# A change to a kernel

A Trainium2 kernel in raw Bass. Each change is traced through the code before it is run; then its result is given, and at the end why.

## The inputs

From the reference program:

~~~python
kernel_name = 'mk_perceiver_d2_seqx_r2_5acb4f'
~~~

The reference program's inputs, by name, type and shape:

~~~text
x: float32 [32, 32, 512]
ctx_1024: float32 [32, 257, 512]
L0_xattn_Wq: float32 [512, 512]
L0_xattn_bq: float32 [512]
L0_xattn_Wk: float32 [512, 512]
L0_xattn_bk: float32 [512]
L0_xattn_Wv: float32 [512, 512]
L0_xattn_bv: float32 [512]
L0_xattn_Wo: float32 [512, 512]
L0_xattn_bo: float32 [512]
L0_attn_Wq: float32 [512, 512]
L0_attn_Wk: float32 [512, 512]
L0_attn_Wv: float32 [512, 512]
L0_attn_gate_w: float32 [512, 512]
L0_attn_gate_b: float32 [512]
L0_attn_p_w: float32 [512, 512]
L0_attn_p_b: float32 [512]
L0_attn_out_w: float32 [512, 512]
L0_attn_out_b: float32 [512]
L0_attn_clock_w: float32 [512, 16]
L0_attn_clock_b: float32 [16]
L0_attn_ln1_g: float32 [512]
L0_attn_ln1_b: float32 [512]
L0_attn_ln2_g: float32 [512]
L0_attn_ln2_b: float32 [512]
L0_attn_mlp_w1: float32 [512, 2048]
L0_attn_mlp_b1: float32 [2048]
L0_attn_mlp_w2: float32 [2048, 512]
L0_attn_mlp_b2: float32 [512]
L0_ffn_Wg: float32 [512, 2048]
L0_ffn_bg: float32 [2048]
L0_ffn_Wu: float32 [512, 2048]
L0_ffn_bu: float32 [2048]
L0_ffn_Wd: float32 [2048, 512]
L0_ffn_bd: float32 [512]
L0_ffn_Wq: float32 [512, 512]
L0_ffn_keys: float32 [4, 64, 2, 64]
L0_ffn_down_embed: float32 [2048, 512]
L0_ffn_up_embed: float32 [2048, 512]
L1_xattn_ln_g: float32 [512]
L1_xattn_ln_b: float32 [512]
L1_xattn_Wq: float32 [512, 1024]
L1_xattn_Wkv: float32 [512, 2048]
L1_xattn_Wm: float32 [512, 1024]
L1_xattn_Wo: float32 [1024, 512]
L1_xattn_bo: float32 [512]
L1_attn_A: float32 [128]
L1_attn_Wb: float32 [512, 128]
L1_attn_bb: float32 [128]
L1_attn_Wc: float32 [128, 512]
L1_attn_bc: float32 [512]
L1_attn_Wd: float32 [512, 512]
L1_attn_bd: float32 [512]
L1_attn_Wdelta: float32 [512, 128]
L1_attn_bdelta: float32 [128]
L1_ffn_fast_b: float32 [16, 16]
L1_ffn_w_fc: float32 [2048, 512]
L1_ffn_w_proj: float32 [512, 2048]
L1_ffn_u: float32 [2048, 16]
L1_ffn_v: float32 [16, 512]
L1_ffn_gate: float32 []
~~~

## The kernel

This version passes the check below. Parts that the changes do not touch are left out, as marked.

~~~python
import numpy as np
import concourse.bass as bass
from concourse import mybir
from contextlib import ExitStack
B, L, D = 32, 32, 512
N = B * L
M = 257
KT_ = D // 128
TT = N // 128
C2 = N // 512
F = 2048
NQ = F // 512
# ... lines 13 to 15 left out
INNER = HD1 * H1
CT = 256
NCH, CB = N // CT, CT // L
OT1 = INNER // 128
PAIRS = B // 2
GROUPS = [(w, half) for w in ("dk", "dv", "dq") for half in range(2)]
EARLY = 4
EPS = 1e-5
def constant_tables():
# ... lines 25 to 30 left out
    base = np.where(np.arange(32)[None, :] < 17, np.cos(ang), np.sin(ang))
# ... lines 32 to 37 left out
    rot = np.zeros((128, 128))
# ... lines 39 to 63 left out
TABLE_AT, at = {}, 0
for _k, _v in TABLES.items():
    TABLE_AT[_k] = (at, _v.shape[1])
    at += _v.shape[1]
TABLE_COLS = at
# ... lines 69 to 73 left out
COLUMN_AT, at = {}, 0
for _k, _n in COLUMNS:
    COLUMN_AT[_k] = at
    at += _n
COLUMN_COLS = at
def perceiver(nc, dram, out):
# ... lines 80 to 85 left out
    with ctx:
        def sb(name, shape, dt=f32):
            return ctx.enter_context(nc.sbuf_tensor(name, shape, dt))
        def sem(name):
            return ctx.enter_context(nc.semaphore(name))
        consts = sb("consts", [128, TABLE_COLS])
        cols = sb("cols", [128, COLUMN_COLS])
        def tab(name, rows=128):
            a, n = TABLE_AT[name]
            return consts[0:rows, a:a + n]
        def col(name, i=0, rows=128):
            a = COLUMN_AT[name] + i
            return cols[0:rows, a:a + 1]
        XT = sb("XT", [128, 4, N])
        small = sb("small", [128, 64])
        moments = sb("moments", [128, 96])
        f32r = mybir.dt.float32r
        PIECES = 8
        with ExitStack() as until_last:
            def shared(name, shape):
                return until_last.enter_context(nc.sbuf_tensor(name, shape, f32))
            Y = shared("Y", [128, 4, N])
            XN = shared("XN", [128, 4, N])
            H = shared("H", [128, 2, 4, N])
            arena = shared("arena", [128, 6, 4, 512])
            RN = 17640
            R = shared("R", [128, RN])
        def over(n):
            until_last.enter_context(nc.sbuf_tensor(f"skip{len(skips)}", [128, n], f32))
            skips.append(n)
        skips = []
        with ExitStack() as until_last:
            def part(name, shape):
                return until_last.enter_context(nc.sbuf_tensor(name, shape, f32r))
# ... lines 120 to 126 left out
        with ExitStack() as until_last:
            def shared_r(name, shape):
                return until_last.enter_context(nc.sbuf_tensor(name, shape, f32r))
            over(10240)
            ctl = shared_r("ctl", [128, 4, 2, 256])
            wmh = shared_r("wmh", [128, 2, 4, 512])
            over(2 * 2048)
            dp_high = shared_r("dp_high", [128, 4, 4, 128])
            dp_low = shared_r("dp_low", [128, 4, 4, 128])
            wml = shared_r("wml", [128, 2, 4, 512])
            over(10304)
# ... lines 138 to 144 stand in the diff
        def region(spec, base=R, limit=RN):
            got, at = {}, 0
            for name, shape in spec:
                n = int(np.prod(shape))
                ap = base[:, at:at + n]
                if len(shape) == 2:
                    ap = ap.rearrange("p (a b) -> p a b", a=shape[0])
                elif len(shape) == 3:
                    ap = ap.rearrange("p (a b c) -> p a b c", a=shape[0], b=shape[1])
                got[name] = ap
                at += n
            assert at <= limit, (at, limit)
            return got
        banks = [ctx.enter_context(nc.psum_tensor(f"bank{i}", [128, 512], f32)) for i in range(8)]
        act_bank_full, act_bank_free = sem("act_bank_full"), sem("act_bank_free")
        dve_bank_full, dve_bank_free = sem("dve_bank_full"), sem("dve_bank_free")
        slot_full = [sem(f"slot_full{i}") for i in range(6)]
# ... lines 162 to 164 left out
        stage_done = sem("stage_done")
        act_step, dve_step, pool_step = sem("act_step"), sem("dve_step"), sem("pool_step")
        in_consts, in_xT, in_xtm, in_ctx32 = sem("in_consts"), sem("in_xT"), sem("in_xtm"), sem("in_ctx32")
        in_small = sem("in_small")
# ... lines 169 to 172 left out
                                                         sem("mt_ready"), sem("m_zero"))
        n_var, n_std = sem("n_var"), sem("n_std")
        out_stored = sem("out_stored")
        S = {n: sem(n) for n in (
# ... lines 177 to 186 stand in the diff
            def new(self, key):
                assert key not in self.at, key
                self.at[key] = self.n
                self.n += 1
                return self.n - 1
        UA, UV = Units(banks[0:4]), Units(banks[4:8])
        loads, slot_of, load_no, uses = [], {}, {}, [0] * 6
# ... lines 194 to 241 left out
        for g_, (w, half) in enumerate(GROUPS):
            plan((w, half), rows4(PROJ[w][0], 0, PROJ[w][1] + 512 * half), g_ % 2)
        for half in range(2):
# ... lines 245 to 255 left out
        released = {}
        def W(name):
            return arena[:, slot_of[name], :, :]
# ... lines 259 to 265 left out
        NS = region([("st", (TT, 6)), ("mv", (TT, 2)), ("std", (1, TT)), ("std1", (1, TT)), ("ratio", (1, TT)), ("warm", (1, 1))],
                    base=moments, limit=96)
        RB = region([("v", (8, 16, 33)), ("ot", (4, N)), ("reset", (1, N)), ("ck", (1, N)), ("p", (4, 256)), ("p2", (1, N)),
                     ("out", (8, 128)), ("rg", (1, N)), ("cw", (4, 16)), ("t", (2, N)), ("pm", (1, 32))])
        RC = region([("sim", (8, 512)), ("kb", (4, 128)), ("Tx", (8, PH, 32)), ("Ex", (8, PH, 32)), ("Ry", (8, PH, 64)),
# ... lines 271 to 275 left out
        CWQ = XN[:, 2:4].rearrange("p a b -> p (a b)").rearrange("p (k n) -> p k n", k=4)
        hid_raw = R[:, 16384:16384 + 1024].rearrange("p (i n) -> p i n", i=2)
        SJ = [H[:, 0], H[:, 1], XN]
        R2 = R[:, 10304:14400]
# ... lines 280 to 286 stand in the diff
        OUT1 = RDx["o"]
        stage_out = [R[:, 5152:5152 + 4096].rearrange("p (b o t) -> p b o t", b=PAIRS, o=4),
                     XNf.rearrange("p (b o t) -> p b o t", b=PAIRS, o=4)]
        norms = H[:, 0, 2, 0:512]
# ... lines 291 to 293 left out
        ct_first = arena[:, 3, :, :].rearrange("p k (b m) -> p k b m", b=2)
# ... lines 295 to 297 left out
        def probs(bb, g, a, n):
            at_ = 320 * (bb % 2) + (a + 33 if bb % 2 else a)
            return RDa["p"][:, g, at_:at_ + n]
        tail = RD["tail"].rearrange("p o (i m) -> p o i m", i=2)
# ... lines 302 to 308 stand in the diff
        y5f = R[:, 13544:17640]
# ... lines 310 to 315 stand in the diff
        LNS = [dict(src=XT, dst=XN, z=rows(RB["ot"]), double=True, plain=True, g="L0_attn_ln1_g", b="L0_attn_ln1_b"),
               dict(src=Y, dst=XN, z=R[:, 8192:12288].rearrange("p (t d) -> p t d", t=TT), double=False, plain=False,
                    g="L0_attn_ln2_g", b="L0_attn_ln2_b"),
               dict(src=XT, dst=Y, z=rows(H[:, 1]), double=False, plain=False, g=None, b=None),
               dict(src=XT, dst=XN, z=R[:, 5152:9248].rearrange("p (t d) -> p t d", t=TT), double=True, plain=False,
# ... lines 321 to 323 left out
        def normed(eng, l, c):
            eng.wait_ge(act_bank_free, UA.at[("feat", l, c, 3)] + 1)
        def b1_order(j):
            return [(o, c) for c in range(C2) for o in range(4)] if j == 0 else [(o, c) for o in range(4) for c in range(C2)]
        def ch(c):
            return slice(512 * c, 512 * c + 512)
        def cs(cc):
            return slice(CT * cc, CT * cc + CT)
        def tl(t):
            return slice(128 * t, 128 * t + 128)
        block = ctx.enter_context(nc.Block())
        @block.tensor
        def _(pe):
            stage = [0]
            mm = nc.tensor.matmul
            def end_stage():
                stage[0] += 1
                pe.drain().then_inc(stage_done, 1)
                pe.wait_ge(stage_done, 4 * stage[0])
            def open_act(key):
                u = UA.new(key)
                if u >= 4:
                    pe.wait_ge(act_bank_free, u - 3)
                return UA.banks[u % 4]
# ... lines 348 to 352 left out
            def on_act(key):
                pe.wait_ge(act_bank_free, UA.at[key] + 1)
            def on_dve(key):
                pe.wait_ge(dve_bank_free, UV.at[key] + 1)
            def weight(name):
                pe.wait_ge(slot_full[slot_of[name]], 16 * load_no[name])
# ... lines 359 to 380 left out
            pe.wait_ge(in_small, 32)
# ... lines 382 to 568 left out
            def split_linear(b, name, o, high, low, c):
                n = piece_no[(name, o)]
                pe.wait_ge(S["w_low"], n + 1)
                for k in range(4):
                    wh, wl = piece_high[:, n % PIECES, k, :], piece_low[:, n % PIECES, k, :]
# ... lines 574 to 626 left out
            for n in range(-LEAD, STEPS + LAG):
# ... lines 628 to 643 left out
                if n >= LAG:
# ... lines 645 to 649 left out
                    linear(b[:, :], W(("cf", j)), tl(t % 4), SJ[j % 3], ch(t // 4)).then_inc(dve_bank_full, 1)
# ... lines 651 to 653 left out
            def memory(pr, units):
                pe.wait_ge(S["d_clo"], pr + 1)
                for o in units:
                    b = open_dve(("mem", pr, o)) if o in (2, 3) else open_act(("mem", pr, o))
                    for k in range(4):
                        wh, wl = wmh[:, o // 4, k, tl(o % 4)], wml[:, o // 4, k, tl(o % 4)]
# ... lines 660 to 663 left out
            def projections():
                for g_, (w, half) in enumerate(GROUPS):
                    for c in range(C2):
                        if g_ == 0:
                            pe.wait_ge(S["d_xlo"], c + 1)
                        for o in range(4):
                            n = 4 * g_ + o
                            pe.wait_ge(S["d_plo"], n + 1)
                            b = open_act((w, half, o, c))
                            for k in range(4):
                                wh, wl = dp_high[:, o, k, :], dp_low[:, o, k, :]
# ... lines 675 to 717 left out
            def weighted(bb):
# ... lines 719 to 721 left out
                def part(lhs, rhs, first, row, stop):
                    for g in range(4):
                        for c in range(4):
                            a = 128 * (4 * (g // 2) + c) + 64 * (g % 2)
                            last = mm(b[32 * c:32 * c + 32, 64 * g:64 * g + 64], lhs[:, 128 * g + 32 * c:128 * g + 32 * c + 32],
                                      rhs[:, a:a + 64], start=(first and g == 0), stop=stop, tile_position=(row, 32 * c),
                                      skip_group_check=True)
                    return last
                part(RD["pt"][:, 2 * i], RD["vt"][:, 2 * i], True, 0, False)
                part(RD["pt"][:, 2 * i + 1], RD["vt"][:, 2 * i + 1], False, 0, False)
# ... lines 732 to 752 stand in the diff
                for h in range(2):
                    weight(("dw", h))
                for o in range(4):
                    b = open_dve(("dw", cc, o))
                    for k in range(8):
                        last = mm(b[:, 0:CT], W(("dw", k // 4))[:, k % 4, tl(o)], OUT1[:, k, :], start=(k == 0), stop=(k == 7))
                    last.then_inc(dve_bank_full, 1)
            for pr in range(PAIRS):
# ... lines 761 to 767 left out
                pe.wait_ge(S["d_self"], pr + 1)
# ... lines 769 to 805 left out
            pe.wait_ge(in_small, 64)
            for c in range(C2):
# ... lines 808 to 810 left out
                linear(b[:, :], W("edb"), slice(0, 128), Y, ch(c)).then_inc(act_bank_full, 1)
            for c in range(C2):
                b = open_dve(("bb", c))
                linear(b[:, :], W("edb"), slice(128, 256), Y, ch(c)).then_inc(dve_bank_full, 1)
            free_after_dve("edb")
            weight("ed")
            for o in range(4):
                for c in range(C2):
# ... lines 819 to 821 left out
                    mm(b[:, :], RE["wc"][:, 0, tl(o)], RE["hh"][:, 0, ch(c)], start=False, stop=True).then_inc(dve_bank_full, 1)
# ... lines 823 to 826 left out
            pe.wait_ge(in_small, 112)
            for c in range(C2):
# ... lines 829 to 831 left out
                for k in range(4):
                    last = mm(b[0:16, :], RF["vT"][:, k, :], y5[:, k, ch(c)], start=(k == 0), stop=(k == 3))
                last.then_inc(act_bank_full, 1)
            def f_scale(j):
# ... lines 836 to 838 left out
                for k in range(4):
                    last = mm(b[:, :], tab("mean_ones"), aw[n % 3][:, k, :], start=(k == 0), stop=(k == 3))
                last.then_inc(dve_bank_full, 1)
            f_scale(0)
# ... lines 843 to 849 stand in the diff
                    on_act(("z2", c))
                    pe.wait_ge(S["f_ylo"], c + 1)
                for o in range(4):
                    b = open_act(("ff", j, c, o))
# ... lines 854 to 860 stand in the diff
                pe.wait_ge(S["f_lo"], 8 * j + 4 * c + 4)
                for o in range(4):
                    b = open_dve(("fp", j, c, o))
                    for k in range(4):
                        for part in (Hh, Hl):
                            last = mm(b[:, :], tern_down[:, 4 * j + k, tl(o)], part[:, k, ch(c)],
                                      start=(k == 0 and part is Hh), stop=(k == 3 and part is Hl))
                    last.then_inc(dve_bank_full, 1)
            for j in range(NQ):
                f_up(j, 0)
                if j == 0:
                    b = open_dve("fps")
                    for i in range(NQ):
# ... lines 874 to 878 left out
                        last.then_inc(S["f_used"] if i < NQ - 1 else dve_bank_full, 1)
# ... lines 880 to 885 left out
        def common(eng, step_sem):
            stage, steps = [0], [0]
            def end_stage():
                stage[0] += 1
                eng.drain().then_inc(stage_done, 1)
                eng.wait_ge(stage_done, 4 * stage[0])
            def step(ins):
                ins.then_inc(step_sem, 1)
                steps[0] += 1
                eng.wait_ge(step_sem, steps[0])
# ... lines 896 to 899 left out
        def _(act):
            end_stage, step = common(act, act_step)
            fn = nc.scalar.activation
            def unit(key):
                u = UA.at[key]
                act.wait_ge(act_bank_full, u + 1)
                return UA.banks[u % 4]
            def copy_out(dst, src):
                fn(dst, src, ACT.Copy).then_inc(act_bank_free, 1)
            def vrow(key):
                act.wait_ge(dve_bank_free, UV.at[key] + 1)
            def warm():
                fn(NS["warm"][:, 0, :], tab("eps"), ACT.Sqrt)
# ... lines 913 to 923 left out
            def features(l, c, dst=None, key="feat"):
                spec = LNS[l]
                for k in range(4):
                    b = unit((key, l, c, k))
                    x = (spec["dst"] if dst is None else dst)[:, k, ch(c)]
                    if spec["g"] and dst is None:
                        fn(x, b[:, :], ACT.Identity, scale=col(spec["g"], k), bias=col(spec["b"], k)).then_inc(act_bank_free, 1)
                    else:
                        copy_out(x, b[:, :])
            def split_high(n):
                if n < len(pieces):
# ... lines 935 to 937 left out
                    act.wait_ge(slot_full[slot_of[name]], 16 * load_no[name])
                    fn(piece_high[:, n % PIECES], W(name)[:, :, tl(o)], ACT.Copy).then_inc(S["w_high"], 1)
            act.wait_ge(in_consts, 32)
            act.wait_ge(a_var, 1)
            fn(small[:, 0:8], RA["mv"][:, :, 1], ACT.Sqrt, bias=tab("eps")).then_inc(a_std, 1)
# ... lines 943 to 1047 left out
            for j in range(NQ):
                for i, (o, c) in enumerate(b1_order(j)):
# ... lines 1050 to 1053 left out
                    fn(hid_raw[:, n % 2], b[:, :], ACT.Gelu, bias=col("L0_attn_mlp_b1", 4 * j + o)).then_inc(act_bank_free, 1)
                    act.wait_ge(act_bank_free, UA.at[("b1", j, o, c)] + 1)
                    fn(hid_high[:, o, ch(c)], hid_raw[:, n % 2], ACT.Copy).then_inc(S["h_high"], 1)
# ... lines 1057 to 1073 left out
            for c in range(C2):
                fn(y_high[:, :, ch(c)], Y[:, :, ch(c)], ACT.Copy).then_inc(S["x_high"], 1)
            for t in range(TT):
                copy_out(RC["sim"][:, t, :], unit(("sim", t))[:, :])
            def hidden_high(u):
                j, o, c = u // 8, u // 2 % 4, u % 2
                vrow(("cu", j, o, c))
                fn(hid_high[:, o, ch(c)], RC["s"][:, u % 4, :], ACT.Copy).then_inc(S["h_high"], 1)
            for j in range(NQ):
                for o in range(4):
                    for c in range(C2):
# ... lines 1085 to 1088 left out
                        fn(RC["s"][:, u % 4, :], b[:, :], ACT.Silu, bias=col("L0_ffn_bg", 4 * j + o)
                           ).then_inc(act_bank_free, 1)
# ... lines 1091 to 1104 left out
            def products(n):
# ... lines 1106 to 1108 left out
                for h in range(PH):
                    for x in range(8):
                        a = 512 * h + 64 * x
                        last = fn(EE[:, n % 2, a:a + 64], RC["Ey"][:, t, h, :], ACT.Copy,
                                  scale=RC["Ex"][:, t, h, 8 * j + x:8 * j + x + 1])
                last.then_inc(S["c_ee"], 1)
            def hidden(j, t):
                b = unit(("ce", j, t))
                fn(SJ[j % 3][:, t % 4, ch(t // 4)], b[:, :], ACT.Silu).then_inc(act_bank_free, 1)
# ... lines 1118 to 1120 left out
            act.wait_ge(dve_bank_full, UV.at[("cd", 3, C2 - 1, 3)] + 1)
# ... lines 1122 to 1128 left out
            for n in range(4, TT * NQ):
                products(n)
                j, t = (n + 2) // TT, (n + 2) % TT
                if j < NQ:
# ... lines 1133 to 1138 stand in the diff
                if pr:
                    act.wait_ge(act_bank_full, UA.at[("mem", pr - 1, OT1 - 1)] + 1)
                fn(cth[:, :, :, :], ct if pr else ct_first, ACT.Copy).then_inc(S["d_chi"], 1)
            def memory(pr, units):
                for o in units:
                    if pr == 1:
                        act.wait_ge(spilled[0], 16 * len(GROUPS) // 2)
                    copy_out(kts[pr % 2][:, o, :, 0:256], unit(("mem", pr, o))[:, :].rearrange("p (i m) -> p i m", i=2))
            def d_piece_high(n):
                if n < 4 * len(GROUPS):
# ... lines 1149 to 1151 left out
                    act.wait_ge(slot_full[slot_of[name]], 16 * load_no[name])
                    fn(dp_high[:, n % 4], W(name)[:, :, tl(n % 4)], ACT.Copy).then_inc(S["d_phi"], 1)
            def exponentials(bb):
                for g in range(4):
                    x = 4 * (bb % 2) + g
                    b = unit(("sc", bb, g))
                    act.wait_ge(S["d_max"], 2 * bb + g // 2 + 1)
                    if bb >= 2:
                        act.wait_ge(dve_bank_full, UV.at[("ptail", bb // 2 - 1)] + 1)
                    else:
                        act.wait_ge(S["d_zero"], 2)
                    fn(RDa["p"][:, g, 320 * (bb % 2):320 * (bb % 2) + 289], b[:, 0:289], ACT.Exp, bias=small[:, 16 + x:17 + x], scale=HD1 ** -0.5,
                       accum_out=small[:, 24 + x:25 + x]).then_inc(act_bank_free, 1)
            def out_rows(pr):
                b = unit(("ot", pr))
# ... lines 1167 to 1179 stand in the diff
                d_piece_high(n)
            memory(0, (0, 1, 4, 5, 6, 7))
            for c in range(C2):
# ... lines 1183 to 1188 stand in the diff
                elif g_ == 1:
                    act.wait_ge(S["d_xlo"], C2)
                for c in range(C2):
                    for o in range(4):
                        copy_out(stage_out[g_ % 2][:, 8 * c:8 * c + 8, o, :],
                                 unit((w, half, o, c))[:, :].rearrange("p (b t) -> p b t", t=64))
# ... lines 1195 to 1216 left out
            fn(small[:, 34:35], small[:, 33:34], ACT.Ln, bias=tab("one")).then_inc(S["e_a"], 1)
            warm()
            deviations(4, 0)
            for c in range(C2):
# ... lines 1221 to 1224 left out
                fn(RE["z"][:, 0, ch(c)], b[:, :], ACT.Identity, bias=col("L1_attn_bdelta")).then_inc(act_bank_free, 1)
            act.wait_ge(act_bank_free, UA.at[("dl", C2 - 1)] + 1)
# ... lines 1227 to 1231 left out
            def mags(n):
# ... lines 1233 to 1235 left out
                if n == 1:
                    act.wait_ge(S["f_ylo"], C2)
                    act.wait_ge(act_bank_full, UA.at[("z", C2 - 1)] + 1)
                if n >= 3:
                    before = MAGS[n - 3]
                    if before[0] == "ff":
                        act.wait_ge(dve_bank_full, UV.at[("fs", before[1])] + 1)
                    elif before[1] == NQ - 1:
                        act.wait_ge(dve_bank_full, UV.at["fps"] + 1)
                    else:
                        act.wait_ge(S["f_used"], before[1] + 1)
                fn(aw[n % 3], raw[i % 2], ACT.Abs).then_inc(S["f_abs"], 1)
            mags(0)
            warm()
# ... lines 1250 to 1252 left out
            for c in range(C2):
                if c:
                    features(5, c)
                normed(act, 5, c)
# ... lines 1257 to 1264 stand in the diff
                for o in range(4):
                    n = 8 * j + 4 * c + o
                    b = unit(("ff", j, c, o))
                    if n >= 2:
                        act.wait_ge(S["f_lo"], n - 1)
                    fn(RF["r"][:, n % 2, :], b[:, :], ACT.Relu, scale=small[:, 40 + 4 * (j % 2) + o:41 + 4 * (j % 2) + o]
                       ).then_inc(act_bank_free, 1)
                    act.wait_ge(act_bank_free, UA.at[("ff", j, c, o)] + 1)
                    fn(Hh[:, o, ch(c)], RF["r"][:, n % 2, :], ACT.Square).then_inc(S["f_hi"], 1)
            for j in range(NQ):
# ... lines 1275 to 1283 left out
        def _(dve):
            end_stage, step = common(dve, dve_step)
            v = nc.vector
            def unit(key):
                u = UV.at[key]
                dve.wait_ge(dve_bank_full, u + 1)
                return UV.banks[u % 4]
            def on_act(key):
                dve.wait_ge(act_bank_free, UA.at[key] + 1)
            def stored(key):
                dve.wait_ge(dve_bank_free, UV.at[key] + 1)
# ... lines 1295 to 1302 left out
            def standardise(l, c):
# ... lines 1304 to 1311 left out
                for t in range(4 * c, 4 * c + 4):
                    v.tensor_scalar(spec["z"][:, t, :], UV.banks[UV.at[("lt", l, t)] % 4][:, :], NS["mv"][:, t, 0:1],
                                    NS["std"][:, 0, t:t + 1], ALU.subtract, ALU.mult).then_inc(dve_bank_free, 1)
# ... lines 1315 to 1325 left out
            def split_low(n):
                if n < len(pieces):
                    name, o = pieces[n]
                    dve.wait_ge(S["w_high"], n + 1)
                    v.tensor_tensor(piece_low[:, n % PIECES], W(name)[:, :, tl(o)], piece_high[:, n % PIECES].bitcast(f32),
                                    ALU.subtract).then_inc(S["w_low"], 1)
# ... lines 1332 to 1595 left out
            def spread(j, t):
# ... lines 1597 to 1607 left out
                if n >= 2:
                    dve.wait_ge(dve_bank_full, UV.at[("pt", (n - 2) // TT, (n - 2) % TT)] + 1)
# ... lines 1610 to 1620 left out
            for n in range(TT * NQ + LAG + 1):
                if n < TT * NQ:
                    spread(n // TT, n % TT)
                if 1 <= n <= TT * NQ:
                    weigh((n - 1) // TT, (n - 1) % TT)
# ... lines 1626 to 1631 stand in the diff
                v.tensor_tensor(ctl[:, :, :, :], ct if pr else ct_first, cth[:, :, :, :].bitcast(f32), ALU.subtract
                                ).then_inc(S["d_clo"], 1)
            def d_piece_low(n):
                if n < 4 * len(GROUPS):
                    dve.wait_ge(S["d_phi"], n + 1)
                    v.tensor_tensor(dp_low[:, n % 4], W(GROUPS[n // 4])[:, :, tl(n % 4)], dp_high[:, n % 4].bitcast(f32),
                                    ALU.subtract).then_inc(S["d_plo"], 1)
            def values(bb):
                for blk in range(2):
                    for half in range(2):
                        b = unit(("vt", bb, blk, half))
                        v.tensor_copy(RD["vt"][:, 2 * (bb % 2) + blk, 512 * half:512 * half + 512], b[:, :]).then_inc(dve_bank_free, 1)
            def maxima(bb):
                for half in range(2):
# ... lines 1646 to 1651 left out
                    v.tensor_scalar(small[:, x:x + 2], small[:, x:x + 2], -HD1 ** -0.5, None, ALU.mult).then_inc(S["d_max"], 1)
# ... lines 1653 to 1662 left out
                                small[:, 24 + 4 * i:28 + 4 * i].unsqueeze(2).to_broadcast([128, 4, 64]), ALU.mult
                                ).then_inc(dve_bank_free, 1)
            def output(cc):
                for o in range(4):
# ... lines 1667 to 1676 stand in the diff
                d_piece_low(n)
            memory(0)
            for c in range(C2):
                dve.wait_ge(S["d_xhi"], c + 1)
                v.tensor_tensor(dx_low[:, :, ch(c)], XN[:, :, ch(c)], dx_high[:, :, ch(c)].bitcast(f32), ALU.subtract
                                ).then_inc(S["d_xlo"], 1)
# ... lines 1683 to 1687 left out
            for pr in range(PAIRS):
# ... lines 1689 to 1707 left out
                if pr:
                    dve.wait_ge(act_bank_full, UA.at[("ot", pr - 1)] + 1)
# ... lines 1710 to 1737 left out
            dve.wait_ge(dve_bank_free, UV.at[("bb", C2 - 1)] + 1)
# ... lines 1739 to 1746 left out
            for c in range(C2):
                dve.wait_ge(S["f_yhi"], c + 1)
                v.tensor_tensor(Yl[:, :, ch(c)], y5[:, :, ch(c)], Yh[:, :, ch(c)].bitcast(f32), ALU.subtract
                                ).then_inc(S["f_ylo"], 1)
            def ternary(name, dst, scale, done):
# ... lines 1752 to 1756 left out
                half = RF["half"][:, 0, :].unsqueeze(1).to_broadcast([128, 4, 512])
                step(v.tensor_scalar(RF["half"][:, 0, :], scale, 0.5, None, ALU.mult))
                step(v.tensor_tensor(dst, w, half, ALU.is_gt))
                step(v.scalar_tensor_tensor(w, w, -1.0, half, ALU.mult, ALU.is_gt))
                v.tensor_tensor(dst, dst.bitcast(f32), w, ALU.subtract).then_inc(done, 1)
            def scale_of(key, dst, cols_at):
                b = unit(key)
                v.tensor_scalar(dst, b[:, :], 1e-5, None, ALU.max).then_inc(dve_bank_free, 1)
                stored(key)
                for o in range(4):
# ... lines 1767 to 1780 stand in the diff
                for o in range(4):
                    n = 8 * j + 4 * c + o
                    dve.wait_ge(S["f_q"], n + 1)
                    v.tensor_tensor(Hl[:, o, ch(c)], RF["r"][:, n % 2, :], Hh[:, o, ch(c)].bitcast(f32), ALU.subtract
                                    ).then_inc(S["f_lo"], 1)
            def f_add(j, c):
                for o in range(4):
                    x = XT[:, o, ch(c)]
# ... lines 1789 to 1794 stand in the diff
                    scale_of("fps", sp_, 48)
                if j + 1 < NQ:
                    up_weights(j + 1)
                f_low(j, 1)
                if j == 0:
                    ternary(("fp", 0), tern_down[:, 0:4, :], sp_, S["f_wp"])
                    dve.wait_ge(S["f_wp"], 1)
                f_add(j, 0)
                if j + 1 < NQ:
                    ternary(("fp", j + 1), tern_down[:, 4 * j + 4:4 * j + 8, :], sp_, S["f_wp"])
# ... lines 1805 to 1808 left out
        def _(pool):
# ... lines 1810 to 1814 left out
            for o in range(4):
                for i, w in enumerate(("bq", "bk")):
                    pool.wait_ge(act_bank_free, UA.at[(w, o, C2 - 1)] + 1)
                    pool.wait_ge(dve_bank_full, UV.at[("r" + w, o, C2 - 1)] + 1)
                    x3 = H[:, 0, i, :].rearrange("p (b l) -> p b l", l=L)
                    g.tensor_tensor(x3, x3, tab("cos").unsqueeze(1).to_broadcast([128, B, L]), ALU.mult).then_inc(S["b_cos"], 1)
# ... lines 1821 to 1841 left out
            pool.wait_ge(dve_bank_full, UV.at[("cu", NQ - 1, 3, C2 - 1)] + 1)
# ... lines 1843 to 1846 left out
            pool.wait_ge(act_bank_full, UA.at[("dq", 1, 3, C2 - 1)] + 1)
            g.memset(RD["tail"], 0.0).then_inc(S["d_zero"], 1)
            g.memset(RDa["p"], 0.0).then_inc(S["d_zero"], 1)
            pool.wait_ge(S["d_zero"], 2)
            pool.wait_ge(act_bank_free, UA.at["m256"] + 1)
            for pr in range(PAIRS):
                pool.wait_ge(S["d_kv"], 32 * (pr + 1))
                if pr == 1:
                    pool.wait_ge(spilled[0], 16 * len(GROUPS) // 2)
                elif pr >= 2:
                    pool.wait_ge(act_bank_full, UA.at[("sc", 2 * (pr - 2) + 1, 3)] + 1)
                if pr:
                    pool.wait_ge(dve_bank_full, UV.at[("vtail", pr - 1, 1)] + 1)
# ... lines 1860 to 1864 left out
                g.tensor_copy(tail[:, :, :, 1:33], RDa["kv"][:, 1].rearrange("p o (i t) -> p o i t", i=2)
                              ).then_inc(S["d_self"], 1)
            end_stage()
            end_stage()
            for n in range(8 * NQ):
                pool.wait_ge(S["f_hi"], n + 1)
                g.tensor_tensor(RF["r"][:, n % 2, :], RF["r"][:, n % 2, :], RF["r"][:, n % 2, :], ALU.mult).then_inc(S["f_q"], 1)
            end_stage()
        @block.sync
        def _(sp):
            slot_last = {}
            def load(i):
                name, s_, src = loads[i]
                if s_ in slot_last:
                    sem_, val = released[slot_last[s_]]
# ... lines 1880 to 1883 left out
                sp.dma_start(dst, src).then_inc(slot_full[s_], 16)
                slot_last[s_] = name
            sp.dma_start(xtm, dram["x_tokens"].rearrange("(t p) d -> p t d", p=128)).then_inc(in_xtm, 16)
            sp.dma_start(consts[:, :], dram["tables"]).then_inc(in_consts, 16)
            sp.dma_start(cols[:, :], dram["columns"]).then_inc(in_consts, 16)
# ... lines 1889 to 1891 left out
            sp.dma_start(RA["bq"][0:1, 0, :], dram["L0_xattn_bq"]).then_inc(in_small, 16)
            sp.dma_start(RA["bk"][0:1, 0, :], dram["L0_xattn_bk"]).then_inc(in_small, 16)
            load(0)
            load(1)
            sp.dma_start(XT[:, :, :], dram["xT"].rearrange("(k p) n -> p k n", p=128)).then_inc(in_xT, 16)
# ... lines 1897 to 1910 left out
            sp.wait_ge(stage_done, 4)
            sp.dma_start(RB["cw"], dram["L0_attn_clock_w"].rearrange("(k p) n -> p k n", p=128)).then_inc(in_small, 16)
            first_split = [i for i, l_ in enumerate(loads) if l_[0] == ("cg", 0)][0]
            for i in range(9, first_split):
                load(i)
            sp.wait_ge(S["x_low"], C2)
            sp.dma_start(CWQ, rows4("L0_ffn_Wq")).then_inc(S["c_wq"], 16)
            load(first_split)
# ... lines 1919 to 1924 stand in the diff
                load(i)
            two = dram["ctxT"].rearrange("(k p) (b m) -> p k b m", p=128, m=M)
            def load_ct(pr, dst):
                for i in range(2):
                    sp.dma_start(dst[:, :, i, :], two[:, :, 2 * pr + i, 0:256]).then_inc(S["d_ct"], 16)
            spill = dram["spill"]
            def load_pair(pr):
                if pr:
                    sp.wait_ge(S["d_self"], pr)
                for w in range(2):
                    sp.dma_start(RDa["kv"][:, w].rearrange("p (g o) t -> p g (o t)", g=2), spill[2 * w:2 * w + 2, pr].rearrange("g p n -> p g n")
                                 ).then_inc(S["d_kv"], 16)
                if pr >= 2:
                    sp.wait_ge(act_bank_full, UA.at[("sc", 2 * (pr - 2) + 1, 3)] + 1)
                sp.dma_start(RDx["q"][:, pr % 2].rearrange("p (g o) t -> p g (o t)", g=2), spill[4:6, pr].rearrange("g p n -> p g n")
# ... lines 1940 to 1951 stand in the diff
            for g_, name in enumerate(GROUPS):
                load(at_ + g_)
                w, half = name
                sp.wait_ge(act_bank_free, UA.at[(w, half, 3, C2 - 1)] + 1)
# ... lines 1956 to 1959 left out
            sp.wait_ge(S["d_plo"], 4 * len(GROUPS))
            sp.wait_ge(act_bank_full, UA.at[("dq", 1, 3, C2 - 1)] + 1)
            load_pair(0)
            for pr in range(PAIRS):
                if pr + 2 < PAIRS:
                    sp.wait_ge(S["d_clo"], pr + 2)
# ... lines 1966 to 1970 left out
            sp.wait_ge(stage_done, 4 * 5)
            sp.dma_start(RE["wc"][:, 0, :], dram["L1_attn_Wc"]).then_inc(in_small, 16)
# ... lines 1973 to 1980 left out
                src = rows4("w_fcT", 0, 512 * j) if kind == "ff" else rows4("w_projT", 512 * j)
                sp.dma_start(raw[i % 2], src).then_inc(raw_full[i % 2], 16)
            load_raw(0)
# ... lines 1984 to 1991 stand in the diff
            sp.dma_start(out.rearrange("(k p) n -> p k n", p=128), XT[:, :, :]).then_inc(out_stored, 16)
            sp.wait_ge(out_stored, 16)
_PLAIN = ["L0_xattn_Wq", "L0_xattn_Wk", "L0_xattn_Wv", "L0_xattn_Wo", "L0_attn_Wq", "L0_attn_Wk", "L0_attn_Wv",
# ... lines 1995 to 1997 left out
def layouts(inputs):
    a = {k: np.ascontiguousarray(v) for k, v in inputs.items()}
    got = {k: a[k] for k in _PLAIN}
    x = a["x"].reshape(N, D)
# ... lines 2002 to 2008 left out
    for name, n in COLUMNS:
        at_ = COLUMN_AT[name]
# ... lines 2011 to 2018 left out
    got["L0_xattn_bk"] = a["L0_xattn_bk"].reshape(1, D)
    keys = a["L0_ffn_keys"]
    kb = np.zeros((128, 4, 128), np.float32)
    for part in range(2):
        for h in range(4):
            o = 64 * (h % 2)
            kb[o:o + 64, 2 * part + h // 2, o:o + 64] = keys[h, :, part, :].T
    got["key_blocks"] = kb
    got["downT"] = np.ascontiguousarray(a["L0_ffn_down_embed"].T)
    got["L1_delta_b"] = np.ascontiguousarray(np.concatenate([a["L1_attn_Wdelta"], a["L1_attn_Wb"]], axis=1))
# ... lines 2029 to 2036 stand in the diff
    from concourse.bass_utils import run_bass_kernel_spmd as _run
    nc = _bacc.Bacc("TRN2", target_bir_lowering=False, num_devices=1)
    arrays = layouts(inputs)
    f32 = mybir.dt.float32
    dram = {k: nc.dram_tensor(f"in_{k}", v.shape, f32, kind="ExternalInput").ap() for k, v in arrays.items()}
    dram["scratch"] = nc.dram_tensor("scratch", (32, 2048), f32).ap()
    dram["spill"] = nc.dram_tensor("spill", (len(GROUPS), PAIRS, 128, 256), f32).ap()
    out = nc.dram_tensor("out_xT", (D, N), f32, kind="ExternalOutput").ap()
    perceiver(nc, dram, out)
    r = _run(nc, [{f"in_{k}": v for k, v in arrays.items()}], core_ids=[0])
    return np.ascontiguousarray(r.results[0]["out_xT"].T).reshape(B, L, D)
~~~

## The check

Each version is built for the chip and then run in the instruction-level simulator with its race detector on. The run must end, and the outputs must be finite and agree with the reference within bounds. A version can fail by a data race, a semaphore race, a deadlock, NaN or inf, wrong values, a read of memory that it has not written, or a refusal by the build. The simulator fills memory that was never written with NaN and refuses most reads of bytes that still belong to an earlier tile.

## Change 1, to the kernel above

~~~diff
--- before.py
+++ after.py
@@ -138,7 +138,14 @@
             dx_high = shared_r("dx_high", [128, 4, N])
             over(1192)
             cth = shared_r("cth", [128, 4, 2, 256])
+        with ExitStack() as until_last:
+            over(28672 + 64)
+            u_parts = until_last.enter_context(nc.sbuf_tensor("u_parts", [128, F], f32r))
+            over(N)
+            z2_parts = until_last.enter_context(nc.sbuf_tensor("z2_parts", [128, N], f32r))
         dx_low = y_low
+        last_high, last_low = sb("last_high", [128, 4, 32], f32r), sb("last_low", [128, 4, 32], f32r)
+        last_raw = tab("rot").rearrange("p (k b) -> p k b", k=4)
         Yh, Yl = sb("Yh", [128, 4, N], f32r), sb("Yl", [128, 4, N], f32r)
         Hh, Hl = sb("Hh", [128, 4, N], f32r), sb("Hl", [128, 4, N], f32r)
         tern_up, tern_down = sb("tern_up", [128, 2, 4, 512], f32r), sb("tern_down", [128, 16, 512], f32r)
@@ -177,10 +184,10 @@
             "b_ckln", "b_clock", "b_gsp", "b_gcs", "b_gcp", "b_pdif", "b_pexp", "b_sq", "b_rn", "b_cos",
             "c_topin", "c_topexp", "c_p", "c_kb", "c_fac", "c_dense", "c_ee", "c_mul", "c_y", "c_wq",
             "w_high", "w_low", "x_high", "x_low", "h_high", "h_low",
-            "d_self", "d_zero", "d_max", "d_ct", "d_chi", "d_clo", "d_whi", "d_wlo", "d_ct256",
-            "d_xhi", "d_xlo", "d_phi", "d_plo", "d_kv",
+            "d_self", "d_zero", "d_max", "d_ct", "d_chi", "d_clo", "d_whi", "d_wlo", "d_last",
+            "d_lhi", "d_llo", "d_xhi", "d_xlo", "d_phi", "d_plo", "d_kv",
             "e_a", "e_sp", "e_cum", "e_exp", "e_hh", "f_abs", "f_wp", "f_wf", "f_yhi",
-            "f_ylo", "f_used", "f_hi", "f_q", "f_lo", "n_plain")}
+            "f_ylo", "f_used", "f_hi", "f_q", "f_lo", "f_zhi", "n_plain")}
         class Units:
             def __init__(self, banks):
                 self.banks, self.at, self.n = banks, {}, 0
@@ -280,7 +287,7 @@
         RD = region([("tail", (8, 128)), ("vtail", (1, 1024)), ("pt", (4, 512))], base=R2, limit=4096)
         RD["vt"] = Y[:, :, :]
         kts = [R[:, 5152 * i:5152 * i + 5152].rearrange("p (o i m) -> p o i m", o=8, i=2) for i in range(2)]
-        RDm = region([("m256", (8, 32)), ("c256", (4, 32))], base=R[:, 14400:15592], limit=1192)
+        RDm = region([("m256", (8, 32))], base=R[:, 14400:15592], limit=1192)
         RDa = region([("p", (4, 612)), ("kv", (2, 8, 64))], base=arena[:, 2:4, :, :].rearrange("p s a b -> p (s a b)"), limit=4096)
         XNf = XN[:, :, :].rearrange("p a b -> p (a b)")
         RDx = region([("o", (8, CT)), ("q", (2, 8, 64)), ("ptail", (1, 512)), ("aot", (2, 256))], base=XNf, limit=4096)
@@ -302,7 +309,7 @@
         RE = region([("dl", (1, N)), ("bb", (1, N)), ("z", (2, N)), ("t", (2, N)), ("reset", (1, N)), ("hh", (1, N)),
                      ("wc", (1, 512))])
         RE["sh"] = R[:, 13544:13544 + N].rearrange("p (b l) -> p b l", l=L)
-        RF = region([("vT", (4, 16)), ("fb", (1, 16)), ("uT", (1, F)), ("z", (1, N)), ("z2", (1, N)),
+        RF = region([("vT", (4, 16)), ("uT", (1, F)), ("z", (1, N)), ("z2", (1, N)),
                      ("half", (1, 512)), ("s", (1, 512)), ("sp", (1, 512)), ("ru", (1, 512)), ("diag", (1, 128)),
                      ("gap", (1, 8)), ("aw", (1, 2048)), ("r", (2, 512))])
         raw = [R[:, 9448 + 2048 * i:9448 + 2048 * i + 2048].rearrange("p (k n) -> p k n", k=4) for i in range(2)]
@@ -310,6 +317,9 @@
         y5 = y5f.rearrange("p (k n) -> p k n", k=4)
         aw = [RF["aw"][:, 0, :].rearrange("p (k n) -> p k n", k=4)] + \
              [y5f[:, 2048 * i:2048 * i + 2048].rearrange("p (k n) -> p k n", k=4) for i in range(2)]
+        LR = 80
+        FB = consts[0:16, TABLE_AT["rot"][0]:TABLE_AT["rot"][0] + LR]
+        UT, Z2 = u_parts[0:LR, :], z2_parts[0:LR, :]
         MAGS = [("ff", 0), ("fa", 0), ("fa", 1), ("fa", 2), ("fa", 3), ("ff", 1), ("ff", 2), ("ff", 3)]
         def rows(ap):
             return ap.rearrange("p a b -> p (a b)").rearrange("p (t d) -> p t d", t=TT)
@@ -732,21 +742,20 @@
                 part(RDx["ptail"][64 * i:64 * i + 33, 0], RD["vtail"][64 * i:64 * i + 33, 0], False, 64 * i, True
                      ).then_inc(dve_bank_full, 1)
             token_rows(3, 0)
-            pe.wait_ge(S["d_ct256"], 16)
-            weight(("dm", 0))
-            weight(("dm", 1))
-            b = open_act("m256")
-            for o in range(OT1):
-                for k in range(4):
-                    last = mm(b[:, 32 * o:32 * o + 32], W(("dm", o // 4))[:, k, tl(o % 4)], RDm["c256"][:, k, :],
-                              start=(k == 0), stop=(k == 3))
-            last.then_inc(act_bank_full, 1)
             pe.wait_ge(S["d_wlo"], 2)
             memory(0, range(2))
             token_rows(3, 1)
             memory(0, range(2, 8))
             for c in range(C2):
                 features(3, c)
+            pe.wait_ge(S["d_llo"], 1)
+            b = open_act("m256")
+            for o in range(OT1):
+                for k in range(4):
+                    wh, wl = wmh[:, o // 4, k, tl(o % 4)], wml[:, o // 4, k, tl(o % 4)]
+                    for i, (w_, c_) in enumerate(((wh, last_high), (wh, last_low), (wl, last_high))):
+                        last = mm(b[:, 32 * o:32 * o + 32], w_, c_[:, k, :], start=(k == 0 and i == 0), stop=(k == 3 and i == 2))
+            last.then_inc(act_bank_full, 1)
             projections()
             memory(1, range(EARLY))
             def output(cc):
@@ -843,7 +852,7 @@
             for c in range(C2):
                 on_act(("z", c))
                 b = open_act(("z2", c))
-                mm(b[0:16, :], RF["fb"][0:16, 0, :], RF["z"][0:16, 0, ch(c)], start=True, stop=True).then_inc(act_bank_full, 1)
+                mm(b[0:LR, :], FB, RF["z"][0:16, 0, ch(c)], start=True, stop=True).then_inc(act_bank_full, 1)
             def f_up(j, c):
                 pe.wait_ge(S["f_wf"], j + 1)
                 if j == 0:
@@ -854,7 +863,7 @@
                     for k in range(4):
                         for part in (Yh, Yl):
                             mm(b[:, :], tern_up[:, j % 2, k, tl(o)], part[:, k, ch(c)], start=(k == 0 and part is Yh), stop=False)
-                    mm(b[:, :], RF["uT"][0:16, 0, 512 * j + 128 * o:512 * j + 128 * o + 128], RF["z2"][0:16, 0, ch(c)],
+                    mm(b[:, :], UT[:, 512 * j + 128 * o:512 * j + 128 * o + 128], Z2[:, ch(c)],
                        start=False, stop=True).then_inc(act_bank_full, 1)
             def f_down(j, c):
                 pe.wait_ge(S["f_wp"], j + 1)
@@ -1133,6 +1142,12 @@
                     if j >= 3 and t == 0:
                         act.wait_ge(dve_bank_full, UV.at[("cf", j - 3, TT - 1)] + 1)
                     hidden(j, t)
+            act.wait_ge(S["d_last"], 16)
+            fn(last_high[:, :, :], last_raw, ACT.Copy).then_inc(S["d_lhi"], 1)
+            act.wait_ge(dve_bank_full, UV.at[("cf", 1, TT - 1)] + 1)
+            for h in range(2):
+                act.wait_ge(slot_full[slot_of[("dm", h)]], 16 * load_no[("dm", h)])
+                fn(wmh[:, h], W(("dm", h)), ACT.Copy).then_inc(S["d_whi"], 1)
             end_stage()
             def split_high(pr):
                 act.wait_ge(S["d_ct"], 32 * (pr + 1))
@@ -1167,13 +1182,8 @@
                 at_ = 64 * (pr % (CB // 2))
                 copy_out(OUT1[:, :, at_:at_ + 64].rearrange("p o (i q) -> p i o q", i=2),
                          b[:, :].rearrange("p (i o q) -> p i o q", i=2, o=8))
-            for h in range(2):
-                act.wait_ge(slot_full[slot_of[("dm", h)]], 16 * load_no[("dm", h)])
-                if h == 0:
-                    warm()
-                fn(wmh[:, h], W(("dm", h)), ACT.Copy).then_inc(S["d_whi"], 1)
+            warm()
             split_high(0)
-            copy_out(RDm["m256"], unit("m256")[:, 0:256].rearrange("p (o b) -> p o b", o=8))
             for c in range(C2):
                 deviations(3, c)
             for n in range(4):
@@ -1183,6 +1193,7 @@
                 features(3, c)
                 normed(act, 3, c)
                 fn(dx_high[:, :, ch(c)], XN[:, :, ch(c)], ACT.Copy).then_inc(S["d_xhi"], 1)
+            copy_out(RDm["m256"], unit("m256")[:, 0:256].rearrange("p (o b) -> p o b", o=8))
             for g_, (w, half) in enumerate(GROUPS):
                 if g_ >= 2:
                     act.wait_ge(spilled[g_ % 2], 16 * (g_ // 2))
@@ -1257,8 +1268,8 @@
                 fn(Yh[:, :, ch(c)], y5[:, :, ch(c)], ACT.Copy).then_inc(S["f_yhi"], 1)
                 copy_out(RF["z"][0:16, 0, ch(c)], unit(("z", c))[0:16, :])
             for c in range(C2):
-                fn(RF["z2"][0:16, 0, ch(c)], unit(("z2", c))[0:16, :], ACT.Copy, scale=col("gate", 0, 16)
-                   ).then_inc(act_bank_free, 1)
+                fn(Z2[:, ch(c)], unit(("z2", c))[0:LR, :], ACT.Copy, scale=col("gate", 0, LR)).then_inc(S["f_zhi"], 1)
+            act.wait_ge(act_bank_free, UA.at[("z2", C2 - 1)] + 1)
             def f_up(j, c):
                 if j:
                     act.wait_ge(dve_bank_full, UV.at[("fp", j - 1, c, 3)] + 1)
@@ -1626,6 +1637,13 @@
                 if n > LAG:
                     j, t = (n - 1 - LAG) // TT, (n - 1 - LAG) % TT
                     add_to_stream(("cf", j, t), t % 4, t // 4)
+                if n == TT * NQ:
+                    dve.wait_ge(S["d_lhi"], 1)
+                    v.tensor_tensor(last_low[:, :, :], last_raw, last_high[:, :, :].bitcast(f32), ALU.subtract).then_inc(S["d_llo"], 1)
+                if TT * NQ < n <= TT * NQ + 2:
+                    h = n - TT * NQ - 1
+                    dve.wait_ge(S["d_whi"], h + 1)
+                    v.tensor_tensor(wml[:, h], W(("dm", h)), wmh[:, h].bitcast(f32), ALU.subtract).then_inc(S["d_wlo"], 1)
             end_stage()
             def split_low(pr):
                 dve.wait_ge(S["d_chi"], pr + 1)
@@ -1667,10 +1685,6 @@
                     x = XT[:, o, cs(cc)]
                     v.scalar_tensor_tensor(x, unit(("dw", cc, o))[:, 0:CT], col("L1_xattn_bo", o), x, ALU.add, ALU.add
                                            ).then_inc(dve_bank_free, 1)
-            dve.wait_ge(act_bank_full, UA.at["m256"] + 1)
-            for h in range(2):
-                dve.wait_ge(S["d_whi"], h + 1)
-                v.tensor_tensor(wml[:, h], W(("dm", h)), wmh[:, h].bitcast(f32), ALU.subtract).then_inc(S["d_wlo"], 1)
             split_low(0)
             layernorm(3)
             for n in range(4):
@@ -1767,14 +1781,26 @@
                     step(v.tensor_tensor_reduce(out=RF["diag"][:, 0, :], in0=dst[:, tl(o)], in1=tab("ident"), scale=1.0,
                                                 scalar=0.0, op0=ALU.mult, op1=ALU.add,
                                                 accum_out=small[:, cols_at + o:cols_at + o + 1]))
-            sp_, sf_, ru = RF["sp"][:, 0, :], RF["s"][:, 0, :], RF["ru"][0:16, 0, :]
+            sp_, sf_, ru = RF["sp"][:, 0, :], RF["s"][:, 0, :], RF["ru"][0:LR, 0, :]
+            def low_rank():
+                for c in range(C2):
+                    dve.wait_ge(S["f_zhi"], c + 1)
+                    v.scalar_tensor_tensor(Z2[32:48, ch(c)], UA.banks[UA.at[("z2", c)] % 4][32:48, :],
+                                           cols[32:48, COLUMN_AT["gate"]:COLUMN_AT["gate"] + 1], Z2[32:48, ch(c)].bitcast(f32),
+                                           ALU.mult, ALU.subtract).then_inc(act_bank_free, 1)
             def up_weights(j):
                 scale_of(("fs", j), sf_, 40 + 4 * (j % 2))
-                step(v.reciprocal(ru, sf_[0:16, :]))
-                u_ = RF["uT"][0:16, 0, 512 * j:512 * j + 512]
+                step(v.reciprocal(ru, sf_[0:LR, :]))
+                at_ = slice(512 * j, 512 * j + 512)
+                u_ = RF["uT"][0:LR, 0, at_]
+                high = RF["half"][64:LR, 0, :]
                 if j == 0:
                     dve.wait_ge(in_small, 112)
                 step(v.tensor_tensor(u_, u_, ru, ALU.mult))
+                step(v.tensor_copy(high, u_[64:LR]))
+                step(v.tensor_copy(UT[64:LR, at_], u_[64:LR]))
+                step(v.tensor_tensor(UT[64:LR, at_], high, UT[64:LR, at_].bitcast(f32), ALU.subtract))
+                step(v.tensor_copy(UT[0:64, at_], u_[0:64]))
                 ternary(("ff", j), tern_up[:, j % 2], sf_, S["f_wf"])
                 dve.wait_ge(S["f_wf"], j + 1)
             def f_low(j, c):
@@ -1789,6 +1815,7 @@
                     v.scalar_tensor_tensor(x, unit(("fp", j, c, o))[:, :], small[:, 48 + o:49 + o], x, ALU.mult, ALU.add
                                            ).then_inc(dve_bank_free, 1)
             up_weights(0)
+            low_rank()
             for j in range(NQ):
                 f_low(j, 0)
                 if j == 0:
@@ -1919,6 +1946,7 @@
             load(first_split + 1)
             sp.wait_ge(stage_done, 4 * 3)
             sp.dma_start(RC["kb"], dram["key_blocks"]).then_inc(S["c_kb"], 16)
+            sp.dma_start(last_raw, dram["ctx_lastT"].rearrange("(k p) b -> p k b", p=128)).then_inc(S["d_last"], 16)
             for i in range(first_split + 2, D_FIRST):
                 if loads[i][0] == ("ce", 2):
                     slot_last.update({s_: "pieces" for s_ in range(2, 6)})
@@ -1940,12 +1968,10 @@
                              ).then_inc(q_full[pr % 2], 16)
             load(D_FIRST)
             load(D_FIRST + 1)
+            sp.wait_ge(*released[slot_last[3]])
+            load_ct(0, ct_first)
             load(D_FIRST + 2)
             load(D_FIRST + 3)
-            sp.wait_ge(*released[slot_last[3]])
-            load_ct(0, ct_first)
-            sp.wait_ge(stage_done, 4 * 4)
-            sp.dma_start(RDm["c256"], dram["ctx_lastT"].rearrange("(k p) b -> p k b", p=128)).then_inc(S["d_ct256"], 16)
             sp.wait_ge(S["d_chi"], 1)
             load_ct(1, ct)
             at_ = D_FIRST + 4
@@ -1984,8 +2010,8 @@
             load_raw(1)
             sp.wait_ge(stage_done, 4 * 6)
             sp.dma_start(RF["vT"], dram["vT"].rearrange("(k p) n -> p k n", p=128)).then_inc(in_small, 16)
-            sp.dma_start(RF["fb"][0:16, 0, :], dram["fast_bT"]).then_inc(in_small, 16)
-            sp.dma_start(RF["uT"][0:16, 0, :], dram["uT"]).then_inc(in_small, 16)
+            sp.dma_start(FB, dram["fast_bT"]).then_inc(in_small, 16)
+            sp.dma_start(RF["uT"][0:LR, 0, :], dram["uT"]).then_inc(in_small, 16)
             for i in range(2, len(last_loads)):
                 load_raw(i)
             sp.wait_ge(stage_done, 4 * 7)
@@ -2029,8 +2055,11 @@
     got["w_fcT"] = np.ascontiguousarray(a["L1_ffn_w_fc"].T)
     got["w_projT"] = np.ascontiguousarray(a["L1_ffn_w_proj"].T)
     got["vT"] = np.ascontiguousarray(a["L1_ffn_v"].T)
-    got["fast_bT"] = np.ascontiguousarray(a["L1_ffn_fast_b"].T)
-    got["uT"] = np.ascontiguousarray(a["L1_ffn_u"].T)
+    got["fast_bT"] = np.zeros((16, 80), np.float32)
+    got["uT"] = np.zeros((80, F), np.float32)
+    for i in range(3):
+        got["fast_bT"][:, 32 * i:32 * i + 16] = a["L1_ffn_fast_b"].T
+        got["uT"][32 * i:32 * i + 16] = a["L1_ffn_u"].T
     return got
 def kernel(**inputs):
     import concourse.bacc as _bacc
~~~

### Trace

1. Hunks in order.
- Allocation: `u_parts`, `z2_parts` (f32r) placed by `over(28672 + 64)`; `last_high`, `last_low` allocated before `Yh`; `last_raw` is a view of `rot`.
- Semaphores: `d_ct256` goes; `d_last`, `d_lhi`, `d_llo`, `f_zhi` come.
- `RDm` loses `c256`; `RF` loses `fb`; `LR = 80`, `FB`, `UT`, `Z2`.
- PE: `m256` moves behind `features(3, c)` and becomes a split f32r product; `z2` gets 80 rows; the `ff` tail reads `UT`, `Z2`.
- ACT: `wmh` and `last_high` are made at the end of the fourth stage; the `m256` copy moves; `Z2` signals `f_zhi`.
- DVE: `last_low`, `wml` inside the loop at n = 32, 33, 34; `low_rank`; longer `up_weights`.
- SP: `last_raw` load, `load_ct(0, ct_first)` earlier, `FB` and an 80-row `uT`. Host: tables of 80.

2. Where do the new tensors lie? The `until_last` stacks close, so each later allocation restarts at the base behind `moments`. Shared sizes in floats: Y 0..4096, XN ..8192, H ..16384, arena ..28672, R ..46312. The over-chain confirms it: 10240+2048+4096+4096+2048+2048+4096+10304+4096+1192+2048 = 46312. `u_parts` starts at 28736 = R+64. In the new `RF`, vT takes 64, so `uT` is R 64..2112, z 2112..3136, z2 3136..4160. `z2_parts` starts at 28736+2048+1024 = R+3136. Both views match their fields exactly. `RF` now ends at 9416, below `raw` at 9448.

3. `last_high` and `last_low` take base 0..256, which is `Y[:, 0, 0:256]`, and push the last-stage tensors up by 256. `Yh` is 256..4352, `Yl` ..8448, `Hh` ..12544, `Hl` ..16640, `tern_up` ..20736, `tern_down` ..28928. So the final 256 columns of `tern_down` (index 15) now cover R 0..256, that is vT and `uT` columns 0..191. Is that harmful? Those columns are written only by `ternary(("fp", 3), ...)`, run at j = 2 after `f_add(2, 0)`. That has waited for fp units PE issues after `f_up(0, 0)` and `f_up(0, 1)`, PE's only readers of UT columns 0..511; vT is read earlier still. TensorE matmuls complete in program order, per the Trainium skill's TensorE page, so the overlap is late enough. The other shifts land on arena, H and XN bytes whose earlier readers belong to preceding work; the `z` of layer 5 is in left-out lines.

4. Is Y dead when `last_high` is written? ACT writes it after the loop over n, whose last `hidden(j, t)` is at n = 29 (j = 3, t = 7) and waits for the unit `("ce", 3, 7)`. If `ce` is the remaining reader of Y, it has finished. The `EE` placement and the `ce` operands are left out. DVE's `last_low` waits `d_lhi`, so it follows. Next overwrite: `RD["vt"]` is Y, written by `values(0)` after a `vt` unit that PE issues after `m256`. Ordered.

5. `last_raw`: the DMA waits `stage_done` 12, after the `rot` use with `bq`/`bk`; 4×32 = 128 columns fit. ACT waits `d_last` 16. DVE's read is behind `d_lhi`. `FB` overwrites the same columns after `stage_done` 24. Closed by the stages.

6. `wmh` spans 12288..16384, which is `H[:, 1]`, alias `SJ[1]`, used for j = 1 only. ACT waits `UV.at[("cf", 1, TT - 1)]` full, so its readers are done. `wml` spans 24576..28672, arena slots 4 and 5. The removed DVE wait on `m256` fits `dm` lying in those slots with the subtraction in place; PE no longer reads `W(("dm", h))`, so the removed wait loses its purpose. `d_whi` orders the read of `wmh`.

7. Can DVE stall the stage? At n = 33 it waits `d_whi` 1, which waits for `dm` to load, which waits for the slot's former weights. If those are a `cf` weight, PE must finish them while DVE is held. At n = 33 DVE has already drained cf index 32−LAG. The last cf, 31, needs a bank freed four units earlier, index 27 with no later `pt` units. A small LAG keeps this free. Both n = 33 and 34 are reached if LAG is at least 2. LAG is left out. SP's reorder only puts `load_ct` ahead of two loads no end-of-stage instruction needs.

8. `m256` order: PE opens memory units, then features, then `m256`, then projections. ACT consumes memory 0,1,4..7, features, `m256`, projections: same order. PE waits `d_wlo` 2 and `d_llo` 1. Each of the eight column groups runs to its stop before the next start, so the clearing of the bank's bits, which the Trainium skill's PSUM page describes, breaks no open sum. Pool waits for the copy's `act_bank_free`. `m256` at R 14400 lies between `dx_high` (ends at R 14400) and `cth` (R 15592).

9. Low-rank arithmetic. Blocks at 0, 32, 64 carry fast_b and u copies; the gaps are zero. `Z2` rows 0:16 and 64:80 hold rounded z, rows 32:48 become z minus rounded z. `UT` rows 0:64 hold rounded u; rows 64:80 end as u minus rounded u, since `high` saves the original in `half` first. The sum is zh·uh + zl·uh + zh·ul. Each in-place DVE write to `u_` and `UT` is followed by `step`. Two-input operations start in one quadrant: 0 for `u_`, `ru`; 64 for `high`, `UT`; 32 for `Z2` and the gate column, with only one PSUM tensor input. `ternary` reuses `half` afterwards in order. All 80 rows of `UT` and `Z2` are written before the matmul. Rows 16..80 of the gate column depend on left-out host lines; if zero, only the correction terms would vanish.

10. `act_bank_free` now gets two DVE increments. Could another increment satisfy the z2 waits? ACT's z copies precede the `z2` instructions on a strict FIFO engine and DVE waits `f_zhi`, so they have counted. ACT then waits for `UA.at[("z2", C2 - 1)] + 1` before freeing anything else. The increments are serialised. DVE reaches `low_rank` after `up_weights(0)`, which needs `fs` 0 from `f_scale(0)` and `mags(0)`, both issued before z2. No cycle. DVE reads a z2 bank only after ACT's read of it; the other z2 bank is different, so no collision.

11. Weighing: every printed dependency closes. The residual risks, in order, are LAG and slot assignment for the early `wml` (hang), the use of Y at the end of that stage (race), and the gate rows (accuracy). The riskiest new access is ACT's write of `last_high` over Y, closed by `hidden(3, 7)` waiting on `("ce", 3, 7)`. The forecast is a pass.

Verdict before the run: it passes the check (chance of passing: 74 in 100).

### Result

The version failed with a data race.

~~~text
RaceCondition: Single-core race (core 0)
READ(last_high) without proper synchronization with prior op WRITE(y_low) which is DVE instruction #1238, but this READ is only synchronized with DVE instructions through #1231.
Prior Instruction I-18092 : DVE TensorTensor wait:S[d_xhi]>=1 out=[dt.float32r@y_low_set:[[4096, 128], [1024, 4], [1, 512]]] in=[dt.float32@XN_set:[[4096, 128], [1024, 4], [1, 512]], dt.float32@dx_high_set:[[4096, 128], [1024, 4], [1, 512]]] op=AluOpType.subtract  update:S[d_xlo]++1
Current Instruction I-5315 :  PE Matmult wait:S[act_bank_free]>=257 out=[dt.float32@bank0_set:[[512, 128], [1, 32]]] in=[dt.float32r@last_high_set:[[128, 128], [1, 32]], dt.float32r@wmh_set:[[4096, 128], [1, 128]]] start_tensor_calc=True stop_tensor_calc=False tile_size=(128, 128) tile_position=(0, 0) 
~~~

## Trying a fix

The current instruction is PE's first `m256` matmul, reading `last_high`; the prior one is DVE's `dx_low` subtraction (`dx_low = y_low`) behind `d_xhi` >= 1. PE is synchronised with DVE only through #1231, the write is #1238. `last_high` and `last_low` take base 0..256, inside `Y`; the message shows that `y_low`, whose placement is left out, covers `last_high`, so it likely lies over `Y` too. Step 4 missed this overwrite. The change put `m256` behind `features(3, c)`. ACT turns those units into `XN` and `dx_high`, signals `d_xhi`, and DVE may overwrite the operands before PE reads them. A wait could only order PE after the damage. The product must precede the features, with ACT's copy moved alike, because `act_bank_free` counts units in order. `last_low`, read in the same block, is mended too.

~~~diff
--- before.py
+++ after.py
@@ -747,6 +747,4 @@
             token_rows(3, 1)
             memory(0, range(2, 8))
-            for c in range(C2):
-                features(3, c)
             pe.wait_ge(S["d_llo"], 1)
             b = open_act("m256")
@@ -757,4 +755,6 @@
                         last = mm(b[:, 32 * o:32 * o + 32], w_, c_[:, k, :], start=(k == 0 and i == 0), stop=(k == 3 and i == 2))
             last.then_inc(act_bank_full, 1)
+            for c in range(C2):
+                features(3, c)
             projections()
             memory(1, range(EARLY))
@@ -1190,9 +1190,9 @@
                 d_piece_high(n)
             memory(0, (0, 1, 4, 5, 6, 7))
+            copy_out(RDm["m256"], unit("m256")[:, 0:256].rearrange("p (o b) -> p o b", o=8))
             for c in range(C2):
                 features(3, c)
                 normed(act, 3, c)
                 fn(dx_high[:, :, ch(c)], XN[:, :, ch(c)], ACT.Copy).then_inc(S["d_xhi"], 1)
-            copy_out(RDm["m256"], unit("m256")[:, 0:256].rearrange("p (o b) -> p o b", o=8))
             for g_, (w, half) in enumerate(GROUPS):
                 if g_ >= 2:
~~~

PE now reads both operands before it signals any layer 3 feature unit. ACT waits for those units before `dx_high`, and DVE waits for `d_xhi` before `dx_low`, so the overwrite follows the reads. Both engines keep one unit order: memory, `m256`, features, projections. The `m256` field lies clear of `dx_high` and was filled early before the change as well. What remains is a later fault in the shifted last-stage tensors or the low-rank rows, which this race may have hidden. Chance of passing: 77 in 100.

The patched version passed the check.

The run confirms that the race is gone; the patched version was not run on a chip. The patch cures the fault: both operands are read before `dx_low` overwrites them. It gives up the change's place for `m256` behind the features, which now follow it on PE.

"The product must precede the features" is too strong, and "A wait could only order PE after the damage" holds only for a wait on PE: DVE could wait for `UA.at["m256"] + 1` on `act_bank_full` before writing `dx_low`, or the tensors could lie on bytes that nothing writes in that span. The message shows that `y_low` overlaps `last_high`; its full place in `Y` was an inference in the try, because the lines that allocate it are left out.

## Why change 1 failed

The rule is the message's: a read must be synchronised with the prior write to the same bytes. Before the change `c256` lay in `RDm`, between `dx_high` and `cth`, and PE issued `m256` ahead of the features.

The Trainium skill's architecture page calls unsynchronised access by independent engines a real hazard; a chip could multiply with low parts of `XN` in place of the context rows (not run).

The trace in hindsight. Step 4 went wrong. It states "Next overwrite: `RD["vt"]` is Y", assuming no earlier writer, although step 3 had placed the tensors on `Y[:, 0, 0:256]`. The diff's context line `dx_low = y_low` names an alias that no step placed.

Printed code gave the place by elimination. At that time XN is the source, `ctl` and `wmh` occupy most of H, the arena holds weights, `dp_high`, `dp_low` and `wml`, and R holds `kts` (its second half serves the layer 3 `z` and `stage_out[0]` first), `dx_high`, `m256` and `cth`. Another 4096 columns past 46312, with `XT`, make 54504, above the 53248 floats of about 208 KiB. Y remains.

Step 8 followed the order of `m256` but not the writers of its operands, and step 11 closed "every printed dependency" on that basis. The `tern_down` overlap of step 3 and the early `wml` of step 7 both remain in the patched version, which passed.

To carry over. When a tensor is allocated over bytes that other names share, list every alias that writes those bytes, including names like `dx_low = y_low`. Check, for each value that the tensor holds, that each write through an alias is ordered either before that value's first write or after all of its reads, above all when a reader is moved later.
